# Selective-scan (Mamba) block followed by a top-2 mixture-of-experts feed-forward layer

A Trainium2 kernel in raw Bass, and a series of changes to it. Each change is traced through the code, then its result is given.

`mamba_block` runs a selective scan over 4 batches, normalises the result into `xlnb`, stores it to `xln_dram` with the residual rows of `xall` in `out`, and forms the gate `logits`. `ffn_block` then ranks the experts on VectorE, sorts the 2048 tokens' two choices into at most 39 slot tiles of 128 rows, and builds token tables and a weight table `wtab` by one-hot matmuls into PSUM. For each tile, GpSimd gathers token rows, TensorE applies the expert weights split into high and low float32r parts, VectorE scales the result by `wtab` and adds it to gathered rows of `out`, and GpSimd scatters the sum back. Every engine has its own instruction stream, and hand-counted semaphores such as `routed`, `counted`, `RS_ok`, `summed`, `xln_done` and `xln_out` order them. Both blocks allocate eight PSUM banks, so each PSUM tensor of `ffn_block` lies where one of `mamba_block` was.

## The inputs

The reference program's inputs, by name, type and shape:

~~~text
x: float32 [4, 512, 512]
ctx_1024: float32 [4, 512, 256]
L0_xattn_in_proj_w: float32 [512, 256]
L0_xattn_conv_w: float32 [512, 4]
L0_xattn_conv_b: float32 [512]
L0_xattn_x_proj_w: float32 [48, 512]
L0_xattn_dt_proj_w: float32 [512, 16]
L0_xattn_dt_proj_b: float32 [512]
L0_xattn_A_log: float32 [512, 16]
L0_xattn_D: float32 [512]
L0_ffn_gate_kernel: float32 [512, 8]
L0_ffn_w0_kernel: float32 [8, 512, 1024]
L0_ffn_w1_kernel: float32 [8, 512, 1024]
L0_ffn_wo_kernel: float32 [8, 1024, 512]
~~~

## The kernel

This version passes the check below. Parts that the changes do not touch are left out, as marked.

~~~python
import concourse.bass as bass
from concourse import mybir
from contextlib import ExitStack
NB, L, DM, DI = 4, 512, 256, 512
DS, DC, DR = 16, 4, 16
P = 128
EB = DI // P
LB = L // P
KB = DM // P
RING = 8
UPH = DS
NT = NB * LB
EPS = 1e-5
fp32 = mybir.dt.float32
ALU = mybir.AluOpType
ACT = mybir.ActivationFunctionType
def mamba_block(nc, x, ctx_in, in_proj_w, conv_w, conv_b, x_proj_w, dt_proj_w, dt_proj_b, A_log, D, gate_w,
                xall, logits, bcs, xln_dram, out):
    ctx = ExitStack()
    with ctx:
        def sb(name, shape, dt=fp32):
            return ctx.enter_context(nc.sbuf_tensor(name, shape, dt))
        def sem(name):
            return ctx.enter_context(nc.semaphore(name))
# ... lines 25 to 61 left out
        dA = [ctx.enter_context(nc.psum_tensor(f"dA{i}", [P, 2, L], fp32)) for i in range(2)]
        yacc = ctx.enter_context(nc.psum_tensor("yacc", [P, 2, L], fp32))
        pp = [ctx.enter_context(nc.psum_tensor(f"pp{i}", [P, L], fp32)) for i in range(2)]
# ... lines 65 to 81 left out
        def order(names, base):
            return {n: base + i for i, n in enumerate(names)}
        T, X, XB, XP = ["T0", "T1"], ["X0", "X1"], ["X2", "X3"], ["XP"]
        DTA, DTB, E, F = ["DT0", "DT1"], ["DT2", "DT3"], ["E0", "E1"], ["F0", "F1"]
        GA, GB = ["G0", "G1"], ["G2", "G3", "LG"]
        CONST = order(["W0", "W1", "XPT", "DTT"], 0)
        FIRST = order(T + X + XB + XP + DTA + DTB, 4)
        TURN0 = order(T + X + XB + XP + F + DTA + DTB, 15)
        LOOP = order(T + E + X + XB + GA + XP + F + DTA + DTB + GB, 28)
        PER_TURN = 20
        TURNS = NB - 2
        LAST = order(E + GA + F + GB, 28 + TURNS * PER_TURN)
        TAIL = order(E + GA + GB, 28 + TURNS * PER_TURN + 9)
        def bank(k):
            return pp[k % 2]
        def before(k, turns=0):
            return k // 2 + (PER_TURN // 2) * turns
        block = ctx.enter_context(nc.Block())
# ... lines 100 to 103 left out
        def row(t, b, i):
            return t[:, bass.ds(b * LB + i, 1), :].rearrange("p a n -> p (a n)")
        def q0(b, h):
            return b * (2 * UPH) + h * UPH
        def known(b, value):
            return isinstance(b, int) and b == value
        def hold(eng, sem, value, least=1):
            if not isinstance(value, int):
                value = eng.to_reg(value)
                eng.wait_ge(sem, least)
            eng.wait_ge(sem, value)
        def start(b, h, n):
            return known(b, 0) and h == 0 and n < 2
        def fresh(b, h, n):
            return known(b, 0) and h == 0 and n < RING
        @block.sync
        def _(sp):
            sp.dma_start(w_rows, in_proj_w.rearrange("(e p) d -> p e d", p=P)).then_inc(small_in, 16)
            sp.dma_start(xp_rows, x_proj_w).then_inc(small_in, 16)
            sp.dma_start(dt_rows, dt_proj_w.rearrange("(e p) r -> p e r", p=P)).then_inc(small_in, 16)
            sp.dma_start(convw[:, :, :], conv_w.rearrange("(e p) c -> p e c", p=P)).then_inc(small_in, 16)
            with nc.allow_non_contiguous_dma(reason="512 values, once"):
                for t, s in ((convb, conv_b), (dtb, dt_proj_b), (Dp, D)):
                    sp.dma_start(t[:, :], s.rearrange("(e p) -> p e", p=P)).then_inc(small_in, 16)
            sp.dma_start(Acol[:, :, :], A_log.rearrange("(e p) n -> p e n", p=P)).then_inc(small_in, 16)
            sp.dma_start(gate[:, :, :], gate_w.rearrange("(e p) n -> p e n", p=P)).then_inc(small_in, 16)
            def load_ctx(b):
                if not known(b, 0):
                    hold(sp, tap_done, (b - 1) * EB + 1)
                sp.dma_start(ctx_rows[:, :, :], ctx_in[bass.ds(b, 1), :, :].rearrange("b (t p) d -> p (b t) d", p=P)).then_inc(ctx_loaded, 16)
            def store_bc(b, uses, turn):
                k = uses["XP"]
                hold(sp, freed[k % 2], before(k, turn) + 1)
                sp.dma_start(bcs[bass.ds(b, 1), :, :].rearrange("a n l -> (a n) l"), xdbl[DR:, :]).then_inc(bcs_out, 16)
            def load_bc(b, h):
                hold(sp, bcs_out, (b + 1) * 16, 16)
                for c in range(UPH // 2):
                    slot = c % 4
                    if not (known(b, 0) and h == 0 and c < 4):
                        hold(sp, dbu_done, q0(b, h) + 2 * (c - 4) + 2)
                        hold(sp, hc_done, q0(b, h) + 2 * (c - 4) + 2)
                    for kind in range(2):
                        lo = kind * DS + 2 * c
                        src = bcs[bass.ds(b, 1), lo:lo + 2, :].rearrange("a n l -> a (n l)")
                        sp.dma_start(bc[:, slot, kind, :, :].rearrange("p n l -> p (n l)"),
                                     src.to_broadcast([P, 2 * L])).then_inc(bc_in[slot], 16)
            def store_xln(b):
                hold(sp, xln_done, b * LB + LB)
                sp.dma_start(xln_dram[bass.ds(b * L, L), :].rearrange("(t p) d -> p t d", p=P), xlnb[:, :, :]).then_inc(xln_out, 16)
                sp.dma_start(out[bass.ds(b, 1), :, :].rearrange("b (t p) d -> p (b t) d", p=P),
                             xall[:, bass.ds(b * LB, LB), :]).then_inc(x1_out, 16)
            load_ctx(0)
            sp.sem_inc(xln_out, 16)
            sp.dma_start(xall[:, :, :], x.rearrange("b (t p) d -> p (b t) d", p=P)).then_inc(x_in, 16)
            store_bc(0, FIRST, 0)
            load_ctx(1)
            load_bc(0, 0)
            load_bc(0, 1)
            store_bc(1, TURN0, 0)
            with sp.Fori(1, NB - 1) as b:
                load_ctx(b + 1)
                load_bc(b, 0)
                load_bc(b, 1)
                store_xln(b - 1)
                store_bc(b + 1, LOOP, b - 1)
            load_bc(NB - 1, 0)
            load_bc(NB - 1, 1)
            store_xln(NB - 2)
            store_xln(NB - 1)
            sp.wait_ge(xln_out, 16 * NB + 16)
            sp.wait_ge(x1_out, 16 * NB)
        @block.gpsimd
        def _(pool):
            g_ = nc.gpsimd
            g_.memset(ident[:, :], 0.0).then_inc(pool_step, 1)
            g_.memset(epsc[:, :], EPS).then_inc(ident_ok, 1)
            hold(pool, pool_step, 1)
            g_.affine_select(out=ident[:, :], in_=ident[:, :], compare_op=ALU.not_equal, fill=1.0, base=0,
                             pattern=[[-1, P]], channel_multiplier=1).then_inc(ident_ok, 1)
            def rstd(rs, mv, nm, n, steps, done):
                g_.tensor_tensor(rs[:, 2, :], rs[:, 0, :], rs[:, 1, :], ALU.mult).then_inc(pool_step, 1)
                hold(pool, pool_step, steps + 1)
                g_.tensor_tensor(rs[:, 2, :], rs[:, 2, :], rs[:, 1, :], ALU.mult).then_inc(pool_step, 1)
                hold(pool, pool_step, steps + 2)
                g_.tensor_scalar(rs[:, 2, :], rs[:, 2, :], -0.5, 1.5, ALU.mult, ALU.add).then_inc(pool_step, 1)
                hold(pool, pool_step, steps + 3)
                g_.tensor_tensor(rs[:, 3, :], rs[:, 2, :], rs[:, 1, :], ALU.mult).then_inc(pool_step, 1)
                hold(pool, pool_step, steps + 4)
                g_.tensor_tensor(nm[:, :], mv[:, :, 0], rs[:, 3, :], ALU.mult).then_inc(pool_step, 1)
                hold(pool, pool_step, steps + 5)
                g_.tensor_scalar(nm[:, :], nm[:, :], -1.0, None, ALU.mult).then_inc(done, 1)
            def unit(b, h, n):
                c = n // 2
# ... lines 197 to 202 left out
                B = bc[:, c % 4, 0, n % 2:n % 2 + 1, :].to_broadcast([P, 2, L])
                g_.tensor_tensor(ring[:, n % RING, :].rearrange("p (e l) -> p e l", e=2),
                                 cols(du, b, h * 2 * L, 2 * L).rearrange("p (e l) -> p e l", e=2), B,
                                 ALU.mult).then_inc(dbu_done, 1)
            def soft(b, i):
                s = slice(i * 2 * L, (i + 1) * 2 * L)
                d, o = cols(delta, b, i * 2 * L, 2 * L), cols(du, b, i * 2 * L, 2 * L)
                def sub():
                    hold(pool, soft_loss, b * 2 + i + 1)
                    g_.tensor_tensor(d, d, o, ALU.subtract).then_inc(soft_sub, 1)
                def add():
                    hold(pool, soft_sub, b * 2 + i + 1)
                    hold(pool, soft_ln, b * 2 + i + 1)
                    g_.tensor_tensor(d, d, spw[:, s], ALU.add).then_inc(delta_ready, 1)
                def times_u():
                    hold(pool, delta_ready, b * 2 + i + 1)
                    hold(pool, u_ready, b + 1)
                    g_.tensor_tensor(o, d, cols(u, b, i * 2 * L, 2 * L), ALU.mult).then_inc(du_ready, 1)
                return [sub, add, times_u]
            def rstd1():
                hold(pool, rstd1_guess, 1)
                rstd(rs1, mv1, nm1, NT, 1, rstd1_ok)
            def rstd2(b):
                hold(pool, guess2, b + 1)
                rstd(rs2, mv2, nm2, LB, 6 + 5 * b, rstd2_ok)
# ... lines 228 to 253 left out
        def _(act):
            a_ = nc.scalar
            def copy_use(dst, k, turn, width=L, parts=P):
                hold(act, filled[k % 2], before(k, turn) + 1)
                a_.activation(dst, bank(k)[0:parts, 0:width], ACT.Copy).then_inc(freed[k % 2], 1)
            def unit(b, h, n):
                if n == 0:
# ... lines 261 to 270 left out
            def ctx_T(uses, turn, i):
                copy_use(ctxT[:, i, :], uses["T%d" % i], turn)
            def tap(b, uses, turn, eb):
                k = uses["X%d" % eb]
                hold(act, filled[k % 2], before(k, turn) + 1)
                a_.activation(cols(u, b, eb * L, L), bank(k)[:, :], ACT.Identity, scale=convw[:, eb, DC - 1:DC],
                              bias=convb[:, eb:eb + 1]).then_inc(tap_done, 1)
            def silu_u(b, uses, turn):
                for name in XB:
                    k = uses[name]
                    hold(act, freed[k % 2], before(k, turn) + 1)
                a_.activation(cols(u, b, 0, EB * L), cols(u, b, 0, EB * L), ACT.Silu).then_inc(u_ready, 1)
            def silu_z(b):
                if not known(b, 0):
# ... lines 285 to 294 left out
            def dt_eb(b, uses, turn, eb):
                k = uses["DT%d" % eb]
                hold(act, filled[k % 2], before(k, turn) + 1)
                a_.activation(spy[:, eb % 2 * L:(eb % 2 + 1) * L], bank(k)[:, :], ACT.Abs, bias=dtb[:, eb:eb + 1]).then_inc(abs_done, 1)
                a_.activation(cols(delta, b, eb * L, L), bank(k)[:, :], ACT.Relu, bias=dtb[:, eb:eb + 1]).then_inc(freed[k % 2], 1)
            def soft(b, i):
                s = slice(i * 2 * L, (i + 1) * 2 * L)
# ... lines 302 to 315 left out
            def guess_1():
                hold(act, stats1, 1)
                guess(rs1, mv1, rstd1_guess, 1)
            def guess_2(b):
                hold(act, stats2, b + 1)
                guess(rs2, mv2, guess2, 3 + 2 * b)
            def xln(b):
                hold(act, rstd2_ok, b + 1)
                hold(act, xln_out, b * 16 + 16)
                for i in range(LB):
                    a_.activation(xlnb[:, i, :], row(xall, b, i), ACT.Identity, scale=rs2[:, 3, i:i + 1], bias=nm2[:, i:i + 1]).then_inc(xln_done, 1)
            def gate_T(uses, turn, i):
                copy_use(gT[:, i, :], uses["G%d" % i], turn)
# ... lines 329 to 392 left out
        def _(dve):
# ... lines 394 to 402 left out
            def times_c(b, h, n):
# ... lines 404 to 407 left out
                C = bc[:, c % 4, 1, n % 2:n % 2 + 1, :].to_broadcast([P, 2, L])
# ... lines 409 to 496 left out
        def _(pe):
            t_ = nc.tensor
            def use(k, turn):
                if k > 1:
                    pe.wait_ge(freed[k % 2], before(k, turn))
# ... lines 502 to 539 left out
            def dt_proj(uses, turn, eb):
                if eb == 0:
                    k = uses["XP"]
                    pe.wait_ge(freed[k % 2], before(k, turn) + 1)
                k = uses["DT%d" % eb]
                use(k, turn)
                t_.matmul(bank(k)[:, :], dtT[:, eb * P:(eb + 1) * P], xdbl[0:DR, :], start=True, stop=True).then_inc(filled[k % 2], 1)
            def y_T(b, h, uses, turn):
                pe.wait_ge(y_gated, b * 2 + h + 1)
# ... lines 549 to 554 left out
            def gate_T(b, uses, turn, i):
                pe.wait_ge(xln_done, b * LB + i + 1)
                k = uses["G%d" % i]
                use(k, turn)
# ... lines 559 to 561 left out
            def logits_of(uses, turn):
                for i in (LB - 2, LB - 1):
                    k = uses["G%d" % i]
                    pe.wait_ge(freed[k % 2], before(k, turn) + 1)
                k = uses["LG"]
                use(k, turn)
# ... lines 568 to 631 left out
NE, FF, TOPK = 8, 1024, 2
TOK = NB * L
KD = DI // P
KF = FF // P
SLOT_TILES = TOK * TOPK // P + NE - 1
ST = SLOT_TILES + 1
f32r, i32, u32 = mybir.dt.float32r, mybir.dt.int32, mybir.dt.uint32
AX = mybir.AxisListType
def ffn_block(nc, logits, xln_dram, w0, w1, wo, out):
    ctx = ExitStack()
    with ctx:
        def sb(name, shape, dt=fp32):
            return ctx.enter_context(nc.sbuf_tensor(name, shape, dt))
        def sem(name):
            return ctx.enter_context(nc.semaphore(name))
        NC = 6
# ... lines 648 to 673 left out
        tok_tab = sb("tok_tab", [P, ST], u32)
        index = [sb(f"index{i}", [P, 1], u32) for i in range(2)]
        acc_index = sb("acc_index", [P, 1], u32)
        out_index = sb("out_index", [P, 1], u32)
        out_tab = sb("out_tab", [P, ST], u32)
        tok1 = sb("tok1", [P, ST])
        none = sb("none", [P, ST])
        wtab = sb("wtab", [P, ST])
        wgt_hi = sb("wgt_hi", [P, TOPK, NT], f32r)
        wgt_lo = sb("wgt_lo", [P, TOPK, NT])
        work = sb("work", [P, 8, 512])
        xg = [work[:, i, :] for i in range(2)]
        gated, inter = work[:, 2:4, :], work[:, 4:6, :]
        acc = [work[:, 6 + i, :] for i in range(2)]
        R = [sb(f"R{k}", [P, NT, P], f32r) for k in range(TOPK)]
        S_tok, S_lo, S_hi = (sb(n, [P, TOPK * NT, ST], f32r) for n in ("S_tok", "S_lo", "S_hi"))
        flat = work[:, :, :].rearrange("p a n -> p (a n)")
        carved = [0]
        def carve(*shape):
            n = 1
            for d in shape:
                n *= d
            part = flat[:, carved[0]:carved[0] + n]
            carved[0] += n
            names = "abc"[:len(shape)]
            return part.rearrange("p (" + " ".join(names) + ") -> p " + " ".join(names), **dict(zip(names, shape)))
        ltri = carve(P)
        ones = carve(P)
        io128 = carve(P)
        segment, total, incl, over, base = (carve(NE, NT) for _ in range(5))
        cand, rest, ohs, pos = (carve(NT, NE) for _ in range(4))
# ... lines 705 to 710 left out
        hp = [ctx.enter_context(nc.psum_tensor(f"hp{i}", [P, 512], fp32)) for i in range(4)]
        xp = ctx.enter_context(nc.psum_tensor("xp", [P, 512], fp32))
        yp = ctx.enter_context(nc.psum_tensor("yp", [P, 512], fp32))
        tp = [ctx.enter_context(nc.psum_tensor(f"tp{i}", [P, 512], fp32)) for i in range(2)]
# ... lines 715 to 725 left out
        LAST = SLOT_TILES - 1
        TURNS = LAST // 2
        assert LAST == 2 * TURNS
        MIN_TURNS = TOK * TOPK // P // 2
        def hold(eng, sem, value, least=1):
            if not isinstance(value, int):
                value = eng.to_reg(value)
                eng.wait_ge(sem, least)
            eng.wait_ge(sem, value)
# ... lines 735 to 739 left out
        def splits(s, c):
            return 4 + NC * s + c + 1
        def loads_of(c, s):
            return 2 + s + (1 if c < 4 else 0)
        out_rows = out.rearrange("b l d -> (b l) d")
        @block.sync
        def _(sp):
            for c in range(NC):
                sp.dma_start(stage[c][:, :, :], weights_of(c, 0)).then_inc(stage_in[c], 16)
            sp.wait_ge(tables_ok, 1)
            e0 = sp.value_load(texp_i[0:1, 0:1], min_val=0, max_val=NE - 1)
            for c in range(NC):
                sp.wait_ge(stage_in[c], 16)
                sp.dma_start(stage[c][:, :, :], weights_of(c, e0), cond=e0 > 0).then_inc(stage_in[c], 16)
            n0 = sp.value_load(nxt_i[0:1, 0:1], min_val=0, max_val=NE - 1)
            for c in range(4):
                sp.wait_ge(hi_done, c + 1)
                sp.wait_ge(lo_done, c + 1)
                sp.dma_start(stage[c][:, :, :], weights_of(c, n0)).then_inc(stage_in[c], 16)
            def reload(s, c, f, e):
                sp.wait_ge(hi_done, splits(s, c))
                sp.wait_ge(lo_done, splits(s, c))
                sp.dma_start(stage[c][:, :, :], weights_of(c, e), cond=f > 0).then_inc(stage_in[c], 16)
            def step(s):
                f = sp.value_load(flag_i[0:1, bass.ds(s + 1, 1)], min_val=0, max_val=1)
                e = sp.value_load(nxt_i[0:1, bass.ds(s + 1, 1)], min_val=0, max_val=NE - 1)
                for c in range(4):
                    reload(s, c, f, e)
                f = sp.value_load(flag_i[0:1, bass.ds(s, 1)], min_val=0, max_val=1)
                e = sp.value_load(nxt_i[0:1, bass.ds(s, 1)], min_val=0, max_val=NE - 1)
                for c in range(4, NC):
                    reload(s, c, f, e)
            step(0)
            turns = sp.value_load(turns_i[0:1, 0:1], min_val=MIN_TURNS, max_val=TURNS)
            with sp.Fori(0, TURNS) as t:
                with sp.If(turns > t):
                    step(2 * t + 1)
                    step(2 * t + 2)
            for c in range(NC):
                hold(sp, stage_in[c], 16 * loads_of(c, 2 * turns + 1), 16)
        @block.gpsimd
        def _(pool):
            g_ = nc.gpsimd
            g_.memset(identf[:, :], 0.0).then_inc(consts, 1)
            g_.memset(ltri[:, :], 1.0).then_inc(consts, 1)
            g_.memset(ones[:, :], 1.0).then_inc(consts, 1)
            g_.memset(segment[:, :, :], 1.0).then_inc(consts, 1)
            g_.iota(io8[:, :], [[1, NE]], base=0, channel_multiplier=0, allow_small_or_imprecise_dtypes=True).then_inc(consts, 1)
            g_.iota(io128[:, :], [[1, P]], base=0, channel_multiplier=0, allow_small_or_imprecise_dtypes=True).then_inc(consts, 1)
            g_.iota(io_st[:, :], [[1, ST]], base=0, channel_multiplier=0, allow_small_or_imprecise_dtypes=True).then_inc(consts, 1)
            g_.iota(io_cap[:, :], [[P, NT]], base=0, channel_multiplier=0, allow_small_or_imprecise_dtypes=True).then_inc(consts, 1)
            g_.iota(tokid[:, :], [[P, NT]], base=1, channel_multiplier=1, allow_small_or_imprecise_dtypes=True).then_inc(consts, 1)
            pool.wait_ge(consts, 9)
            g_.memset(segment[:, :, 0:1], 0.0).then_inc(consts, 1)
            g_.affine_select(out=identf[:, :], in_=identf[:, :], compare_op=ALU.not_equal, fill=1.0, base=0,
                             pattern=[[-1, P]], channel_multiplier=1).then_inc(consts, 1)
            g_.affine_select(out=ltri[:, :], in_=ltri[:, :], compare_op=ALU.is_gt, fill=0.0, base=0,
                             pattern=[[1, P]], channel_multiplier=-1).then_inc(consts, 1)
            def gather(half, parity):
                s = 2 * half + parity
                if not isinstance(s, int):
                    hold(pool, xg_in[parity], 16 * half, 16)
                g_.tensor_copy(index[parity][:, :], tok_tab[:, bass.ds(s, 1)]).then_inc(index_ok, 1)
                hold(pool, index_ok, s + 1)
                if not isinstance(s, int):
                    hold(pool, xT_done, s - 1)
                g_.indirect_dma_start(out=xg[parity][:, :], out_offset=None, in_=xln_dram,
                                      in_offset=bass.IndirectOffsetOnAxis(ap=index[parity][:, 0:1], axis=0)).then_inc(xg_in[parity], 16)
            def gather_acc(s, parity):
                g_.tensor_copy(acc_index[:, :], tok_tab[:, bass.ds(s, 1)]).then_inc(acc_index_ok, 1)
                hold(pool, acc_index_ok, s + 1)
                if not (isinstance(s, int) and s == 0):
                    hold(pool, scattered, 16 * s, 16)
                g_.indirect_dma_start(out=acc[parity], out_offset=None, in_=out_rows,
                                      in_offset=bass.IndirectOffsetOnAxis(ap=acc_index[:, 0:1], axis=0)).then_inc(acc_in, 16)
            def scatter(s, parity):
                hold(pool, summed, s + 2)
                g_.tensor_copy(out_index[:, :], out_tab[:, bass.ds(s, 1)]).then_inc(out_index_ok, 1)
                hold(pool, out_index_ok, s + 1)
                g_.indirect_dma_start(out=out_rows, out_offset=bass.IndirectOffsetOnAxis(ap=out_index[:, 0:1], axis=0),
                                      in_=acc[parity], in_offset=None, bounds_check=TOK - 1, oob_is_err=False).then_inc(scattered, 16)
            pool.wait_ge(tabled, 1)
            gather(0, 0)
            gather(0, 1)
            gather_acc(0, 0)
            turns = pool.value_load(turns_i[0:1, 0:1], min_val=MIN_TURNS, max_val=TURNS)
            with pool.Fori(0, TURNS) as t:
                with pool.If(turns > t):
                    for j in range(2):
                        gather(t + 1, j)
                        scatter(2 * t + j, j)
                        gather_acc(2 * t + j + 1, 1 - j)
            scatter(2 * turns, 0)
            hold(pool, scattered, 32 * turns + 16, 16)
        @block.scalar
        def _(act):
            s_ = nc.scalar
            act.wait_ge(gap_ok, 1)
            s_.activation(expd[:, :], gap[:, :], ACT.Exp).then_inc(gap_exp, 1)
            def split(c, loads):
                hold(act, stage_in[c], 16 * loads, 16)
                s_.copy(w_hi[c][:, :, :], stage[c][:, :, :]).then_inc(hi_done, 1)
            def split_if(f, s, c):
                with act.If(f > 0):
                    split(c, loads_of(c, s))
                with act.Else():
                    hold(act, hi_done, splits(s, c) - 1)
                    act.sem_inc(hi_done, 1)
            def x_part(s):
                hold(act, xT_done, s + 1)
                s_.copy(xT_hi[:, :, :], xp[:, :].rearrange("p (k t) -> p k t", t=P)).then_inc(x_hi, 1)
            def step(s, y=True):
                f = act.value_load(flag_i[0:1, bass.ds(s + 1, 1)], min_val=0, max_val=1)
                for h in range(2):
                    hold(act, h_done, 4 * s + h + 1)
                    if h == 0 and y:
                        hold(act, inter_done, 2 * s)
                    s_.activation(gated[:, h, :], hp[h][:, :], ACT.Silu).then_inc(silu_done, 1)
                    split_if(f, s, h)
                hold(act, h_done, 4 * s + 3)
                split_if(f, s, 2)
                x_part(s + 1)
                hold(act, h_done, 4 * s + 4)
                split_if(f, s, 3)
                if y:
                    hold(act, y_done, s)
                f = act.value_load(flag_i[0:1, bass.ds(s, 1)], min_val=0, max_val=1)
                for h in range(2):
                    hold(act, iT_done, 2 * s + h + 1)
                    s_.copy(iT_hi[:, 4 * h:4 * h + 4, :], tp[h][:, :].rearrange("p (k t) -> p k t", t=P)).then_inc(i_hi, 1)
                for c in range(4, NC):
                    split_if(f, s, c)
            act.wait_ge(tables_ok, 1)
            for c in range(4):
                split(c, 2)
            x_part(0)
            step(0, y=False)
            turns = act.value_load(turns_i[0:1, 0:1], min_val=MIN_TURNS, max_val=TURNS)
            with act.Fori(0, TURNS) as t:
                with act.If(turns > t):
                    step(2 * t + 1)
                    step(2 * t + 2)
        @block.vector
        def _(dve):
            v = nc.vector
            def over_e(a, n=NT):
                return a.unsqueeze(2).to_broadcast([P, n, NE])
            def over_t(a, n=NT):
                return a.unsqueeze(1).to_broadcast([P, n, NE])
            dve.wait_ge(consts, 12)
            source = logits
            for k in range(TOPK):
# ... lines 892 to 897 left out
                dve.wait_ge(routed, n + 2)
                v.scalar_tensor_tensor(cand[:, :, :], cand[:, :, :], -float(NE), over_t(io8[:, :]), ALU.mult, ALU.add).then_inc(routed, 1)
                dve.wait_ge(routed, n + 3)
                v.tensor_reduce(first[:, :], cand[:, :, :], axis=AX.X, op=ALU.min).then_inc(routed, 1)
                dve.wait_ge(routed, n + 4)
                v.tensor_tensor(oh[:, k, :, :], cand[:, :, :], over_e(first[:, :]), ALU.is_equal).then_inc(routed, 1)
                if k == 0:
                    dve.wait_ge(routed, 5)
                    v.scalar_tensor_tensor(rest[:, :, :], oh[:, 0, :, :], -3e38, logits[:, :, :], ALU.mult, ALU.add).then_inc(routed, 1)
                    source = rest
            dve.wait_ge(routed, 11)
            v.tensor_tensor(gap[:, :], top[:, 1, :], top[:, 0, :], ALU.subtract).then_inc(gap_ok, 1)
            v.tensor_tensor(ohs[:, :, :], oh[:, 0, :, :], oh[:, 1, :, :], ALU.add).then_inc(ohs_ok, 1)
            dve.wait_ge(gap_exp, 1)
            v.tensor_scalar(wgt[:, 1, :], expd[:, :], 1.0, None, ALU.add).then_inc(routed, 1)
            dve.wait_ge(routed, 12)
            v.reciprocal(wgt[:, 0, :], wgt[:, 1, :]).then_inc(routed, 1)
            dve.wait_ge(routed, 13)
            v.tensor_tensor(wgt[:, 1, :], wgt[:, 0, :], expd[:, :], ALU.mult).then_inc(routed, 1)
            dve.wait_ge(counted, 2)
            v.tensor_copy(total[:, :, :].rearrange("p e t -> p t e"), hp[1][:, 0:P].rearrange("p (t e) -> p t e", e=NE)).then_inc(routed, 1)
            dve.wait_ge(routed, 15)
            v.tensor_tensor_scan(incl[:, :, :].rearrange("p e t -> p (e t)"), segment[:, :, :].rearrange("p e t -> p (e t)"),
                                 total[:, :, :].rearrange("p e t -> p (e t)"), 0.0, ALU.mult, ALU.add).then_inc(routed, 1)
            dve.wait_ge(routed, 16)
            v.tensor_tensor(over[:, :, :], incl[:, :, NT - 1:NT].to_broadcast([P, NE, NT]),
                            io_cap[:, :].unsqueeze(1).to_broadcast([P, NE, NT]), ALU.is_gt).then_inc(routed, 1)
            dve.wait_ge(routed, 17)
            v.tensor_reduce(ntile[:, :], over[:, :, :], axis=AX.X, op=ALU.add).then_inc(routed, 1)
            dve.wait_ge(routed, 18)
            v.tensor_tensor_scan(tend[:, :], ones[:, 0:NE], ntile[:, :], 0.0, ALU.mult, ALU.add).then_inc(routed, 1)
            dve.wait_ge(routed, 19)
            v.tensor_tensor(ntile[:, :], tend[:, :], ntile[:, :], ALU.subtract).then_inc(routed, 1)
            v.tensor_tensor(incl[:, :, :], incl[:, :, :], total[:, :, :], ALU.subtract).then_inc(routed, 1)
            dve.wait_ge(routed, 21)
            v.scalar_tensor_tensor(base[:, :, :], ntile[:, :].unsqueeze(2).to_broadcast([P, NE, NT]), float(P), incl[:, :, :], ALU.mult, ALU.add).then_inc(routed, 1)
            dve.wait_ge(routed, 22)
            v.tensor_tensor(pos[:, :, :], hp[0][:, 0:P].rearrange("p (t e) -> p t e", e=NE),
                            base[:, :, :].rearrange("p e t -> p t e"), ALU.add).then_inc(routed, 1)
            dve.wait_ge(routed, 23)
            for k in range(TOPK):
                v.tensor_tensor(oh[:, k, :, :], oh[:, k, :, :], pos[:, :, :], ALU.mult).then_inc(routed, 1)
            dve.wait_ge(routed, 25)
            v.tensor_reduce(slotf[:, :, :].rearrange("p k t -> p (k t)"), oh[:, :, :, :].rearrange("p k t e -> p (k t) e"), axis=AX.X, op=ALU.add).then_inc(routed, 1)
            dve.wait_ge(routed, 26)
            v.tensor_copy(sloti[:, :, :], slotf[:, :, :]).then_inc(routed, 1)
# ... lines 944 to 947 left out
            dve.wait_ge(routed, 29)
            v.tensor_copy(quo[:, :], quo_i[:, :]).then_inc(routed, 1)
            v.tensor_copy(rem[:, :], rem_i[:, :]).then_inc(routed, 1)
            dve.wait_ge(routed, 31)
            tend_b = over_t(tend[:, :], ST)
            v.tensor_tensor(table8[:, :, :], tend_b, over_e(io_st[:, :], ST), ALU.is_le).then_inc(routed, 1)
            dve.wait_ge(routed, 32)
            v.tensor_reduce(texp[:, :], table8[:, :, :], axis=AX.X, op=ALU.add).then_inc(routed, 1)
            dve.wait_ge(routed, 33)
            v.tensor_scalar(texp[:, :], texp[:, :], float(NE - 1), None, ALU.min).then_inc(routed, 1)
            dve.wait_ge(routed, 34)
            v.memset(flag[:, 0:1], 1.0).then_inc(routed, 1)
            v.tensor_tensor(flag[:, 1:ST], texp[:, 1:ST], texp[:, 0:ST - 1], ALU.not_equal).then_inc(routed, 1)
            v.tensor_tensor(table8[:, :, :], over_t(io8[:, :], ST), over_e(texp[:, :], ST), ALU.is_equal).then_inc(routed, 1)
            dve.wait_ge(routed, 37)
            v.tensor_tensor(table8[:, :, :], table8[:, :, :], tend_b, ALU.mult).then_inc(routed, 1)
            dve.wait_ge(routed, 38)
            v.tensor_reduce(tend_of[:, :], table8[:, :, :], axis=AX.X, op=ALU.add).then_inc(routed, 1)
            dve.wait_ge(routed, 39)
            v.tensor_tensor(table8[:, :, :], tend_b, over_e(tend_of[:, :], ST), ALU.is_le).then_inc(routed, 1)
            dve.wait_ge(routed, 40)
            v.tensor_reduce(nxt[:, :], table8[:, :, :], axis=AX.X, op=ALU.add).then_inc(routed, 1)
            dve.wait_ge(routed, 41)
            v.tensor_scalar(nxt[:, :], nxt[:, :], float(NE - 1), None, ALU.min).then_inc(routed, 1)
            dve.wait_ge(routed, 42)
            v.tensor_copy(texp_i[:, :], texp[:, :]).then_inc(routed, 1)
            v.tensor_copy(nxt_i[:, :], nxt[:, :]).then_inc(routed, 1)
            v.tensor_copy(flag_i[:, :], flag[:, :]).then_inc(routed, 1)
            v.tensor_copy(tiles_i[:, :], tend[:, NE - 1:NE]).then_inc(routed, 1)
            dve.wait_ge(routed, 46)
            v.tensor_scalar(turns_i[:, :], tiles_i[:, :], 1, None, ALU.logical_shift_right).then_inc(routed, 1)
            dve.wait_ge(routed, 47)
            dve.sem_inc(tables_ok, 1)
            v.tensor_tensor(S_lo[:, :, :], quo[:, :].unsqueeze(2).to_broadcast([P, TOPK * NT, ST]),
                            io_st[:, :].unsqueeze(1).to_broadcast([P, TOPK * NT, ST]), ALU.is_equal).then_inc(routed, 1)
            dve.wait_ge(routed, 48)
            for k in range(TOPK):
                part = slice(k * NT, (k + 1) * NT)
                v.tensor_tensor(S_tok[:, part, :], S_lo[:, part, :].bitcast(fp32), tokid[:, :].unsqueeze(2).to_broadcast([P, NT, ST]), ALU.mult).then_inc(routed, 1)
            dve.wait_ge(routed, 50)
            for k in range(TOPK):
                v.tensor_tensor(R[k][:, :, :], rem[:, k * NT:(k + 1) * NT].unsqueeze(2).to_broadcast([P, NT, P]),
                                io128[:, :].unsqueeze(1).to_broadcast([P, NT, P]), ALU.is_equal).then_inc(RS_ok, 1)
            def split(c, done):
                hold(dve, hi_done, done)
                v.tensor_tensor(w_lo[c][:, :, :], stage[c][:, :, :], w_hi[c][:, :, :].bitcast(fp32), ALU.subtract).then_inc(lo_done, 1)
            split(0, 1)
            dve.wait_ge(counted, 2 + TOPK)
            v.tensor_scalar(tok1[:, :], hp[2][:, 0:ST], -1.0, None, ALU.add).then_inc(routed, 1)
            dve.wait_ge(routed, 51)
            v.tensor_scalar(tok_tab[:, :], tok1[:, :], 0.0, None, ALU.max).then_inc(routed, 1)
            v.tensor_scalar(none[:, :], tok1[:, :], 0.0, float(2 * TOK), ALU.is_lt, ALU.mult).then_inc(routed, 1)
            dve.wait_ge(routed, 53)
            v.tensor_tensor(out_tab[:, :], tok1[:, :], none[:, :], ALU.add).then_inc(tabled, 1)
            def split_if(f, s, c):
                with dve.If(f > 0):
# ... lines 1004 to 1007 left out
            def x_part(s):
                hold(dve, x_hi, s + 1)
                v.tensor_tensor(xT_lo[:, :, :], xp[:, :].rearrange("p (k t) -> p k t", t=P), xT_hi[:, :, :].bitcast(fp32), ALU.subtract).then_inc(x_lo, 1)
            def sum_rows(s, parity):
                hold(dve, y_done, s + 1)
                hold(dve, acc_in, 16 * s + 16, 16)
                v.scalar_tensor_tensor(acc[parity], yp[:, :], wtab[:, bass.ds(s, 1)], acc[parity], ALU.mult, ALU.add).then_inc(summed, 1)
            def step(s, parity, y=True):
                f = dve.value_load(flag_i[0:1, bass.ds(s + 1, 1)], min_val=0, max_val=1)
                split_if(f, s, 0)
                split_if(f, s, 1)
                for h in range(2):
                    hold(dve, h_done, 4 * s + 3 + h)
                    hold(dve, silu_done, 2 * s + h + 1)
                    if not (isinstance(s, int) and s == 0):
                        hold(dve, iT_done, 2 * s - 1 + h)
                    v.tensor_tensor(inter[:, h, :], hp[2 + h][:, :], gated[:, h, :], ALU.mult).then_inc(inter_done, 1)
                    if h == 0:
                        split_if(f, s, 2)
                x_part(s + 1)
                split_if(f, s, 3)
                if y:
                    sum_rows(s - 1, 1 - parity)
                f = dve.value_load(flag_i[0:1, bass.ds(s, 1)], min_val=0, max_val=1)
                for h in range(2):
                    hold(dve, i_hi, 2 * s + h + 1)
                    v.tensor_tensor(iT_lo[:, 4 * h:4 * h + 4, :], tp[h][:, :].rearrange("p (k t) -> p k t", t=P),
                                    iT_hi[:, 4 * h:4 * h + 4, :].bitcast(fp32), ALU.subtract).then_inc(i_lo, 1)
                for c in range(4, NC):
                    split_if(f, s, c)
            split(1, 2)
            x_part(0)
            split(2, 3)
            split(3, 4)
            def over_s(a):
                return a.rearrange("p k t -> p (k t)").unsqueeze(2).to_broadcast([P, TOPK * NT, ST])
            v.tensor_copy(wgt_hi[:, :, :], wgt[:, :, :]).then_inc(routed, 1)
            dve.wait_ge(routed, 54)
            v.tensor_tensor(wgt_lo[:, :, :], wgt[:, :, :], wgt_hi[:, :, :].bitcast(fp32), ALU.subtract).then_inc(routed, 1)
            v.tensor_tensor(S_hi[:, :, :], S_lo[:, :, :].bitcast(fp32), over_s(wgt_hi[:, :, :].bitcast(fp32)), ALU.mult).then_inc(routed, 1)
            dve.wait_ge(routed, 56)
            v.tensor_tensor(S_lo[:, :, :], S_lo[:, :, :].bitcast(fp32), over_s(wgt_lo[:, :, :]), ALU.mult).then_inc(routed, 1)
            dve.wait_ge(routed, 57)
            dve.sem_inc(RS_ok, 1)
            step(0, 0, y=False)
            dve.wait_ge(counted, 3 + TOPK)
            v.tensor_copy(wtab[:, :], yp[:, 0:ST]).then_inc(routed, 1)
            dve.wait_ge(routed, 58)
            dve.sem_inc(summed, 1)
            turns = dve.value_load(turns_i[0:1, 0:1], min_val=MIN_TURNS, max_val=TURNS)
            with dve.Fori(0, TURNS) as t:
                with dve.If(turns > t):
                    step(2 * t + 1, 1)
                    step(2 * t + 2, 0)
            sum_rows(2 * turns, 0)
        @block.tensor
        def _(pe):
            t_ = nc.tensor
            pe.wait_ge(consts, 12)
            pe.wait_ge(ohs_ok, 1)
            both = ohs[:, :, :].rearrange("p t e -> p (t e)")
            t_.matmul(hp[0][:, 0:P], ltri[:, :], both, start=True, stop=True).then_inc(counted, 1)
            t_.matmul(hp[1][:, 0:P], ones[:, :], both, start=True, stop=True).then_inc(counted, 1)
            for k in range(TOPK):
                pe.wait_ge(RS_ok, k + 1)
# ... lines 1073 to 1075 left out
            def x_T(half, parity):
                s = 2 * half + parity
                pe.wait_ge(xg_in[parity], 16 * half + 16)
                if not (isinstance(s, int) and s == 0):
                    pe.wait_ge(x_lo, s)
                for k in range(KD):
                    last = t_.transpose(xp[:, k * P:(k + 1) * P], xg[parity][:, k * P:(k + 1) * P], identf[:, :])
                last.then_inc(xT_done, 1)
# ... lines 1084 to 1102 left out
            def outer(s):
# ... lines 1104 to 1107 left out
                pe.wait_ge(lo_done, splits(s, 5))
                product(yp, iT_hi, iT_lo, range(4, 8), w_hi[5], w_lo[5], False, True).then_inc(y_done, 1)
            def inter_T(s):
                for h in range(2):
                    pe.wait_ge(inter_done, 2 * s + h + 1)
                    if not (isinstance(s, int) and s == 0):
                        pe.wait_ge(i_lo, 2 * s - 1 + h)
                    for k in range(4):
                        last = t_.transpose(tp[h][:, k * P:(k + 1) * P], inter[:, h, k * P:(k + 1) * P], identf[:, :])
                    last.then_inc(iT_done, 1)
            x_T(0, 0)
            inner(0)
            x_T(0, 1)
            inter_T(0)
            pe.wait_ge(RS_ok, TOPK + 1)
            for i, part in enumerate((S_hi, S_lo)):
                for k in range(TOPK):
                    for t in range(NT):
                        last = t_.matmul(yp[:, 0:ST], R[k][:, t, :], part[:, k * NT + t, :], start=(i + k + t == 0),
                                         stop=(i == 1 and k * NT + t == TOPK * NT - 1))
            last.then_inc(counted, 1)
            pe.wait_ge(tables_ok, 1)
            turns = pe.value_load(turns_i[0:1, 0:1], min_val=MIN_TURNS, max_val=TURNS)
            with pe.Fori(0, TURNS) as t:
                with pe.If(turns > t):
                    for j in range(2):
                        s = 2 * t + 1 + j
                        inner(s)
                        x_T(t + 1, j)
                        outer(s - 1)
                        inter_T(s)
            outer(2 * turns)
def model(nc, x, ctx_in, in_proj_w, conv_w, conv_b, x_proj_w, dt_proj_w, dt_proj_b, A_log, D, gate_w, w0, w1, wo, out):
    ctx = ExitStack()
    with ctx:
        logits = ctx.enter_context(nc.sbuf_tensor("logits", [P, NT, 8], fp32))
        bcs = nc.dram_tensor("bcs", [NB, 2 * DS, L], fp32).ap()
        xln_dram = nc.dram_tensor("xln_dram", [TOK, DI], fp32).ap()
        with nc.sbuf_tensor("xall", [P, NT, DI], fp32) as xall:
            mamba_block(nc, x, ctx_in, in_proj_w, conv_w, conv_b, x_proj_w, dt_proj_w, dt_proj_b, A_log, D, gate_w, xall, logits, bcs, xln_dram, out)
        ffn_block(nc, logits, xln_dram, w0, w1, wo, out)
_INS = (['x', 'ctx_1024'] + ['L0_xattn_' + n for n in ('in_proj_w', 'conv_w', 'conv_b', 'x_proj_w', 'dt_proj_w', 'dt_proj_b', 'A_log', 'D')]
        + ['L0_ffn_' + n for n in ('gate_kernel', 'w0_kernel', 'w1_kernel', 'wo_kernel')])
def kernel(**inputs):
# ... lines 1152 to 1157 left out
    for name in _INS:
        a = _np.ascontiguousarray(inputs[name])
        arrays[f"in_{name}_dram"] = a
        args.append(nc.dram_tensor(f"in_{name}_dram", a.shape, _mybir.dt.from_np(a.dtype), kind="ExternalInput").ap())
    args.append(nc.dram_tensor("out_0_dram", (4, 512, 512), _mybir.dt.float32, kind="ExternalOutput").ap())
# ... lines 1163 to 1166 left out
~~~

## The check

Each version is built for the chip and then run in the instruction-level simulator with its race detector on. The run must end, and the outputs must be finite and agree with the reference within bounds. A version can fail by a data race (a PSUM bank conflict among them), a semaphore race, a deadlock, NaN or inf, wrong values, a read of memory that it has not written, or a refusal by the build. The simulator fills memory that was never written with NaN and refuses most reads of bytes that still belong to an earlier tile.

## Change 1, to the kernel above

~~~diff
--- before.py
+++ after.py
@@ -686,7 +686,9 @@
         gated, inter = work[:, 2:4, :], work[:, 4:6, :]
         acc = [work[:, 6 + i, :] for i in range(2)]
         R = [sb(f"R{k}", [P, NT, P], f32r) for k in range(TOPK)]
-        S_tok, S_lo, S_hi = (sb(n, [P, TOPK * NT, ST], f32r) for n in ("S_tok", "S_lo", "S_hi"))
+        S_tok = sb("S_tok", [P, TOPK * NT, ST], f32r)
+        S_w = sb("S_w", [P, TOPK * NT, 2 * ST], f32r)
+        S_hi, S_lo = S_w[:, :, 0:ST], S_w[:, :, ST:2 * ST]
         flat = work[:, :, :].rearrange("p a n -> p (a n)")
         carved = [0]
         def carve(*shape):
@@ -978,7 +980,7 @@
             v.tensor_scalar(turns_i[:, :], tiles_i[:, :], 1, None, ALU.logical_shift_right).then_inc(routed, 1)
             dve.wait_ge(routed, 47)
             dve.sem_inc(tables_ok, 1)
-            v.tensor_tensor(S_lo[:, :, :], quo[:, :].unsqueeze(2).to_broadcast([P, TOPK * NT, ST]),
+            v.tensor_tensor(S_lo, quo[:, :].unsqueeze(2).to_broadcast([P, TOPK * NT, ST]),
                             io_st[:, :].unsqueeze(1).to_broadcast([P, TOPK * NT, ST]), ALU.is_equal).then_inc(routed, 1)
             dve.wait_ge(routed, 48)
             for k in range(TOPK):
@@ -1044,15 +1046,17 @@
             v.tensor_copy(wgt_hi[:, :, :], wgt[:, :, :]).then_inc(routed, 1)
             dve.wait_ge(routed, 54)
             v.tensor_tensor(wgt_lo[:, :, :], wgt[:, :, :], wgt_hi[:, :, :].bitcast(fp32), ALU.subtract).then_inc(routed, 1)
-            v.tensor_tensor(S_hi[:, :, :], S_lo[:, :, :].bitcast(fp32), over_s(wgt_hi[:, :, :].bitcast(fp32)), ALU.mult).then_inc(routed, 1)
+            v.tensor_tensor(S_hi, S_lo.bitcast(fp32), over_s(wgt_hi[:, :, :].bitcast(fp32)), ALU.mult).then_inc(routed, 1)
             dve.wait_ge(routed, 56)
-            v.tensor_tensor(S_lo[:, :, :], S_lo[:, :, :].bitcast(fp32), over_s(wgt_lo[:, :, :]), ALU.mult).then_inc(routed, 1)
+            v.tensor_tensor(S_lo, S_lo.bitcast(fp32), over_s(wgt_lo[:, :, :]), ALU.mult).then_inc(routed, 1)
             dve.wait_ge(routed, 57)
             dve.sem_inc(RS_ok, 1)
             step(0, 0, y=False)
             dve.wait_ge(counted, 3 + TOPK)
             v.tensor_copy(wtab[:, :], yp[:, 0:ST]).then_inc(routed, 1)
             dve.wait_ge(routed, 58)
+            v.tensor_tensor(wtab[:, :], wtab[:, :], yp[:, ST:2 * ST], ALU.add).then_inc(routed, 1)
+            dve.wait_ge(routed, 59)
             dve.sem_inc(summed, 1)
             turns = dve.value_load(turns_i[0:1, 0:1], min_val=MIN_TURNS, max_val=TURNS)
             with dve.Fori(0, TURNS) as t:
@@ -1120,11 +1124,9 @@
             x_T(0, 1)
             inter_T(0)
             pe.wait_ge(RS_ok, TOPK + 1)
-            for i, part in enumerate((S_hi, S_lo)):
-                for k in range(TOPK):
-                    for t in range(NT):
-                        last = t_.matmul(yp[:, 0:ST], R[k][:, t, :], part[:, k * NT + t, :], start=(i + k + t == 0),
-                                         stop=(i == 1 and k * NT + t == TOPK * NT - 1))
+            for k in range(TOPK):
+                for t in range(NT):
+                    last = t_.matmul(yp[:, 0:2 * ST], R[k][:, t, :], S_w[:, k * NT + t, :], start=(k + t == 0), stop=(k * NT + t == TOPK * NT - 1))
             last.then_inc(counted, 1)
             pe.wait_ge(tables_ok, 1)
             turns = pe.value_load(turns_i[0:1, 0:1], min_val=MIN_TURNS, max_val=TURNS)
~~~

The change packs `S_hi` and `S_lo` side by side in one tensor `S_w`, runs one set of matmuls over `2 * ST` columns of `yp`, and adds the two halves into `wtab`. Two things are to be checked: whether each view of `S_w` is fully written before the matmuls read it, and whether `summed` is raised only after both halves of `yp` are in `wtab`.

`S_w` has 32 rows of `2 * ST` = 80 columns; `S_hi` is columns 0 to 39 and `S_lo` is columns 40 to 79. VectorE writes the mask into `S_lo`, multiplies it into `S_hi`, and after `dve.wait_ge(routed, 56)` rewrites `S_lo` in place. Both products span all 32 rows, and `dve.wait_ge(routed, 57)` stands before `dve.sem_inc(RS_ok, 1)`. The two `R` writes give `RS_ok` 2, so `pe.wait_ge(RS_ok, TOPK + 1)` needs that third increment. Every column of `S_w` is therefore complete when PE reads it.

The 32 matmuls write the same 80 columns of `yp`, within one 512-column bank. Only `k + t == 0` starts the group; the other 31 accumulate. `last` raises `counted`, and matmuls complete in program order, so both halves are final at `dve.wait_ge(counted, 3 + TOPK)`.

The copy of columns 0 to 39 brings `routed` to 58. The add waits for it, reads columns 40 to 79 and brings `routed` to 59. `summed` is raised behind `dve.wait_ge(routed, 59)`, when `wtab` holds the high plus the low sum.

Verdict: it passes the check.

Result: the version passed the check.

## Change 2, to the kernel above

~~~diff
--- before.py
+++ after.py
@@ -1053,6 +1053,8 @@
             dve.wait_ge(counted, 3 + TOPK)
             v.tensor_copy(wtab[:, :], yp[:, 0:ST]).then_inc(routed, 1)
             dve.wait_ge(routed, 58)
+            v.tensor_tensor(wtab[:, :], wtab[:, :], yp[:, ST:2 * ST], ALU.add).then_inc(routed, 1)
+            dve.wait_ge(routed, 59)
             dve.sem_inc(summed, 1)
             turns = dve.value_load(turns_i[0:1, 0:1], min_val=MIN_TURNS, max_val=TURNS)
             with dve.Fori(0, TURNS) as t:
~~~

The change adds `yp[:, ST:2 * ST]` into `wtab` after the copy from `yp[:, 0:ST]`, with one more wait on `routed`. Two things are to be checked: whether `yp[:, ST:2 * ST]` holds written values that belong in the weights when it is read, and whether `routed` reaches 59 exactly when the sum in `wtab` is complete.

The group that `dve.wait_ge(counted, 3 + TOPK)` waits for has 2 × 2 × 16 = 64 matmuls, and each one writes `yp[:, 0:ST]`, columns 0 to 39. The `S_hi` and `S_lo` products both accumulate there, so the weights are already whole in those 40 columns. PE's `product(yp, ...)` belongs to `outer`, first issued as `outer(0)` inside the `Fori`, behind this group.

PSUM has 8 banks. `dA`, `yacc` and `pp` took 4, 2 and 2 of them; `hp`, `xp`, `yp` and `tp` now take 4, 1, 1 and 2. In that order `yp` is the sixth bank, the second half of `yacc`. By the Trainium skill's PSUM page, a group's first matmul clears status bits over its bank and leaves the data it does not write. Columns 40 to 79 therefore still belong to `yacc` when the added instruction reads `yp[:, ST:2 * ST]`, and the read is refused.

The count on `routed` is right: the copy makes 58, the add 59. It only orders a bad sum; a chip would add whatever `yacc` left there to every routing weight.

Verdict: it reads memory that it has not written, or goes out of bounds.

Result: the version read memory that it had not written, or went out of bounds.

~~~text
RuntimeError: Attempt to read data for psum tensor yp (id: 11) accessed memory that's potentially conflicting with
  - yacc (line 63, 
~~~

## Change 3, to the kernel above

~~~diff
--- before.py
+++ after.py
@@ -129,29 +129,27 @@
             sp.dma_start(gate[:, :, :], gate_w.rearrange("(e p) n -> p e n", p=P)).then_inc(small_in, 16)
             def load_ctx(b):
                 if not known(b, 0):
-                    hold(sp, tap_done, (b - 1) * EB + 1)
+                    sp.wait_ge(tap_done, (b - 1) * EB + 1)
                 sp.dma_start(ctx_rows[:, :, :], ctx_in[bass.ds(b, 1), :, :].rearrange("b (t p) d -> p (b t) d", p=P)).then_inc(ctx_loaded, 16)
             def store_bc(b, uses, turn):
                 k = uses["XP"]
-                hold(sp, freed[k % 2], before(k, turn) + 1)
+                sp.wait_ge(freed[k % 2], before(k, turn) + 1)
                 sp.dma_start(bcs[bass.ds(b, 1), :, :].rearrange("a n l -> (a n) l"), xdbl[DR:, :]).then_inc(bcs_out, 16)
             def load_bc(b, h):
-                hold(sp, bcs_out, (b + 1) * 16, 16)
+                sp.wait_ge(bcs_out, (b + 1) * 16)
                 for c in range(UPH // 2):
                     slot = c % 4
                     if not (known(b, 0) and h == 0 and c < 4):
-                        hold(sp, dbu_done, q0(b, h) + 2 * (c - 4) + 2)
-                        hold(sp, hc_done, q0(b, h) + 2 * (c - 4) + 2)
+                        sp.wait_ge(dbu_done, q0(b, h) + 2 * (c - 4) + 2)
+                        sp.wait_ge(hc_done, q0(b, h) + 2 * (c - 4) + 2)
                     for kind in range(2):
                         lo = kind * DS + 2 * c
                         src = bcs[bass.ds(b, 1), lo:lo + 2, :].rearrange("a n l -> a (n l)")
                         sp.dma_start(bc[:, slot, kind, :, :].rearrange("p n l -> p (n l)"),
                                      src.to_broadcast([P, 2 * L])).then_inc(bc_in[slot], 16)
             def store_xln(b):
-                hold(sp, xln_done, b * LB + LB)
+                sp.wait_ge(xln_done, b + 1)
                 sp.dma_start(xln_dram[bass.ds(b * L, L), :].rearrange("(t p) d -> p t d", p=P), xlnb[:, :, :]).then_inc(xln_out, 16)
-                sp.dma_start(out[bass.ds(b, 1), :, :].rearrange("b (t p) d -> p (b t) d", p=P),
-                             xall[:, bass.ds(b * LB, LB), :]).then_inc(x1_out, 16)
             load_ctx(0)
             sp.sem_inc(xln_out, 16)
             sp.dma_start(xall[:, :, :], x.rearrange("b (t p) d -> p (b t) d", p=P)).then_inc(x_in, 16)
@@ -171,7 +169,6 @@
             store_xln(NB - 2)
             store_xln(NB - 1)
             sp.wait_ge(xln_out, 16 * NB + 16)
-            sp.wait_ge(x1_out, 16 * NB)
         @block.gpsimd
         def _(pool):
             g_ = nc.gpsimd
~~~

The change replaces `hold` with `sp.wait_ge` in the sync engine's helpers, makes `store_xln` wait for `xln_done` at `b + 1`, and removes the store of `xall` to `out` with its final wait. Two things are to be checked: whether every row of `xlnb` is written before `store_xln` reads it, and whether `out` holds the rows that `gather_acc` reads.

`xln(b)` writes four rows of `xlnb`, each raising `xln_done`, so batch `b` is complete at 4b + 4: 4, 8, 12, 16. `store_xln` now waits for 1, 2, 3, 4. For batch 3 it asks for 4, which `xln(0)` alone supplies, so this wait does not tie `store_xln(3)` to `xln(3)`.

`xln_out` starts at 16 and each store adds 16: 32, 48, 64, 80. ScalarE's `xln(3)` waits for 64, meant to say that `store_xln(2)` has finished with `xlnb`. On SP, `store_xln(NB - 1)` directly follows `store_xln(NB - 2)`, and its wait for 4 passes without `xln(3)`. Both DMAs can be in flight, so the wait for 64 can be met by the increment to 64 or the one to 80. The Trainium skill's DMA page warns of this: the later DMA's engine counts can fill in for the earlier's.

`store_xln(3)` also races with the rows of `xln(3)`, which come behind that wait on ScalarE. The removed DMA filled `out`, so `gather_acc(0, 0)` would read unwritten rows, later still, in `ffn_block`.

Verdict: it fails with a semaphore race.

Result: the version failed with a semaphore race.

~~~text
SemaphoreRace: Activation (I-1820) waits for semaphore $143 xln_out >= 64, which can be met by SP (I-398) (incremented it to 64) and also by SP (I-400) (incremented it to 80): on hardware the wait may pass after either.
~~~
